# A change to a kernel

A Trainium2 kernel in Tile for eight cores. Each change is traced through the code before it is run; then its result is given, and at the end why.

## The inputs

From the reference program:

~~~python
kernel_name = 'mk_seq_preln_d1_jaxref_r8_9670b2'
~~~

The reference program's inputs, by name, type and shape, before any split over the cores:

~~~text
L0_attn_x: bfloat16 [16, 256, 128]
L0_attn_Wq: bfloat16 [128, 128]
L0_attn_Wk: bfloat16 [128, 128]
L0_attn_Wv: bfloat16 [128, 128]
L0_attn_Wo: bfloat16 [128, 128]
L0_ffn_Wqkv: bfloat16 [6, 128, 3072]
L0_ffn_q_scale: bfloat16 [6, 64]
L0_ffn_k_scale: bfloat16 [6, 64]
L0_ffn_Wo: bfloat16 [6, 1024, 128]
L0_ffn_ln_g: bfloat16 [6, 128]
L0_ffn_ln_b: bfloat16 [6, 128]
L0_ffn_W1: bfloat16 [6, 128, 682]
L0_ffn_b1: bfloat16 [6, 682]
L0_ffn_W2: bfloat16 [6, 341, 128]
L0_ffn_b2: bfloat16 [6, 128]
~~~

## The kernel

This version passes the check below.

~~~python
import contextlib
import math
import ml_dtypes
import numpy as np
from concourse import bass, mybir
from concourse.alu_op_type import AluOpType as Alu
F32 = mybir.dt.float32
BF = mybir.dt.bfloat16
Act = mybir.ActivationFunctionType
AX = mybir.AxisListType
DEPTH = 6
NEG = -1.0e30
def input_shard_spec():
    return {"L0_attn_x": (("core_a", "core_b", "hbm"), None, None)}
def _consts():
    cols = {}
    parts = []
    def add(name, arr):
        a = np.zeros((128, arr.shape[1]), np.float32)
        a[: arr.shape[0]] = arr
        o = sum(p.shape[1] for p in parts)
        cols[name] = (o, arr.shape[1])
        parts.append(a)
    add("ident", np.eye(128))
    add("ones", np.full((128, 128), 1.0 / 128))
    add("center", np.eye(128) - 1.0 / 128)
    p = np.arange(128)
    add("tri", np.where(p[None, :] > p[:, None], NEG, 0))
    E4 = np.zeros((128, 2, 32))
    for which in range(2):
        for half in range(2):
            E4[half * 64:(half + 1) * 64, which, 2 * half + which] = 1
    add("E", E4.reshape(128, 64))
    pm = np.zeros((128, 128))
    pm[p, p ^ 32] = 1
    add("perm", pm)
    m = np.zeros((128, 2, 4, 2, 32), np.float32)
    a = p % 32
    b = np.arange(32)
    m[:, :, :, 0, :] = np.where(b[None, :] < a[:, None], NEG, 0)[:, None, None]
    m[:, :, :, 1, :] = np.where(b[None, :] > a[:, None], NEG, 0)[:, None, None]
    m[:32, 0, :, 0, :] = NEG
    add("lmask", m.reshape(128, 512))
    return np.concatenate(parts, 1).astype(ml_dtypes.bfloat16), cols
def _rope():
    half = np.arange(0, 64, 2, dtype=np.float64)
    inv = 1.0 / 10000.0 ** (half / 64)
    t = np.arange(256, dtype=np.float64)
    fr = t[:, None] * inv[None, :]
    base = (half + 0.4 * 64) / (1.4 * 64)
    power = (t - 128) / 16
    sc = base[None, :] ** power[:, None]
    cos, sin = np.cos(fr), np.sin(fr)
    out = np.zeros((128, 4, 256), np.float32)
    for which in range(2):
        s = sc if which == 0 else 1.0 / sc
        C = np.concatenate([cos * s, cos * s], 1).T
        S = np.concatenate([sin * s, -sin * s], 1).T
        out[:64, 2 * which] = C
        out[64:, 2 * which] = C
        out[:64, 2 * which + 1] = S
        out[64:, 2 * which + 1] = S
    kb = np.full((128, 1), 0.5 * math.log(LNS), np.float32)
    for c in range(4):
        kb[[32 * c, 32 * c + 2]] += math.log(8.0)
    cap = np.full((128, 1), 1e12, np.float32)
    for c in range(4):
        cap[[32 * c, 32 * c + 2]] *= 8.0
    tiny = np.full((128, 1), LNS * 1e-33, np.float32)
    return np.concatenate([out.reshape(128, 1024), kb, cap, tiny], 1).astype(np.float32)
def kernel(tc, ins, outs):
    with contextlib.ExitStack() as es:
        _Kernel(tc, ins, outs, es).run()
CH = [(0, 128), (128, 256), (341, 469), (469, 597), (256, 341), (597, 682)]
LNS = 65536.0
class _Kernel:
    def __init__(self, tc, ins, outs, es):
        self.tc, self.nc, self.ins, self.out = tc, tc.nc, ins, outs[0]
        self.cst = es.enter_context(tc.sbuf_pool(name="cst", bufs=1))
        self.wp = es.enter_context(tc.sbuf_pool(name="wp", bufs=2))
        self.dr = es.enter_context(tc.tile_pool(name="dr", bufs=2, space=bass.MemoryType.DRAM))
        self.ps = es.enter_context(tc.psum_pool(name="ps", bufs=3))
        self.wk = es.enter_context(tc.sbuf_pool(name="wk", bufs=2))
        self.W = {}
        self.cur = 0
        self.last_tab = None
        self.at = [(-1, 0), (-1, 0)]
        self.ready = 0
    def bank(self, tag, name, dt=F32):
        bufs = BANKS[tag]
        return self.ps.tile([128, 512 if dt == F32 else 1024], dt, name="%s_%d" % (name, self.cur), tag="ps_" + tag, bufs=bufs)
    def tab_op(self, ins):
        if self.last_tab is not None:
            self.tc.add_manual_dep(ins.ins, self.last_tab.ins.name, mybir.DependencyInfo(
                mybir.DependencyClass.NoSync, mybir.DependencyReason.DATA), reason="table order")
        self.last_tab = ins
        return ins
    def act(self, *a, **k):
        return self.tab_op(self.nc.scalar.activation(*a, **k))
    def C(self, name, rows=128):
        o, n = self.cc[name]
        return self.cb[:rows, o:o + n]
    def eng(self, e):
        return {"v": self.nc.vector, "p": self.nc.gpsimd, "s": self.nc.scalar}[e]
    def copy(self, e, dst, src):
        if e == "s":
            self.nc.scalar.copy(dst, src)
        else:
            self.eng(e).tensor_copy(dst, src)
    def queue(self, e):
        return {"y": self.nc.sync, "p": self.nc.gpsimd, "s": self.nc.scalar}[e]
    def pc(self, i, l):
        return self.pcol[:, i, l:l + 1]
    def setup(self):
        nc, ins, cst = self.nc, self.ins, self.cst
        cb_np, self.cc = _consts()
        cdram = nc.inline_tensor(cb_np, name="cbf")
        rdram = nc.inline_tensor(_rope(), name="rope")
        self.tab_op(nc.scalar.preload_act_table_set("natural_log_exp_and_others"))
        self.xrow = cst.tile([128, 2, 2, 128], BF, name="xrow")
        self.cb = cst.tile([128, cb_np.shape[1]], BF, name="cb")
        self.w0 = cst.tile([128, 4, 128], BF, name="w0")
        nc.sync.dma_start(self.xrow[:, 0], ins["L0_attn_x"][0, :, :].rearrange("(p i) d -> p i d", i=2))
        nc.scalar.dma_start(self.cb[:, 0:512], cdram[:, 0:512])
        for i, n in enumerate(["Wq", "Wk", "Wv", "Wo"]):
            (nc.sync if i % 2 else nc.scalar).dma_start(self.w0[:, i, :], ins["L0_attn_" + n][:, :])
        nc.sync.dma_start(self.xrow[:, 1], ins["L0_attn_x"][1, :, :].rearrange("(p i) d -> p i d", i=2))
        nc.sync.dma_start(self.cb[:, 512:], cdram[:, 512:])
        prow = cst.tile([6, 64 + 64 + 128 + 128 + 682 + 128], BF, name="prow")
        off = 0
        poff = {}
        for key, src, n in (("qs", "L0_ffn_q_scale", 64), ("ks", "L0_ffn_k_scale", 64), ("g", "L0_ffn_ln_g", 128),
                            ("b", "L0_ffn_ln_b", 128), ("b1", "L0_ffn_b1", 682), ("b2", "L0_ffn_b2", 128)):
            poff[key] = off
            nc.gpsimd.dma_start(prow[:, off:off + n], ins[src][:, :])
            off += n
        self.prow, self.poff = prow, poff
        rope = cst.tile([128, 1027], F32, name="rope")
        self.rope = rope[:, 0:1024].rearrange("p (a b c) -> p a b c", a=2, b=2)
        self.kb = rope[:, 1024:1027]
        self.load_layer(0)
        nc.sync.dma_start(rope[:], rdram[:, :])
        self.load_layer(1)
        self.epsb = cst.tile([128, 1], F32, name="epsb")
        nc.vector.memset(self.epsb[:], 1e-5)
        self.xs = {}
        for b in range(2):
            for k in range(2):
                t = cst.tile([128, 256], BF, name="xs%d%d" % (b, k))
                nc.vector.memset(t[64:128, 0:1], 0.0)
                self.xs[b, k] = t
        self.x1 = [cst.tile([128, 256], F32, name="x1_%d" % b) for b in range(2)]
        self.sres = [cst.tile([128, 256], F32, name="sres%d" % b) for b in range(2)]
        self.mine = [cst.tile([128, 256], BF, name="mine%d" % b) for b in range(2)]
        self.w0T = cst.tile([128, 4, 128], BF, name="w0T")
        self.w0p = cst.tile([128, 2, 16, 32], BF, name="w0p")
        nc.vector.memset(self.w0p[:], 0.0)
    def params(self):
        nc = self.nc
        pst = self.bank("s", "pst")
        self.pcol = self.cst.tile([128, 11, 6], F32, name="pcol")
        self.lnb = self.cst.tile([128, 6], BF, name="lnb")
        specs = [(i, h, k, 0, 64) for i, k in enumerate(("qs", "ks")) for h in (0, 64)]
        specs += [(2, 0, "g", 0, 128), (3, 0, "b", 0, 128), (4, 0, "b2", 0, 128)]
        specs += [(5 + i, 0, "b1", a, b) for i, (a, b) in enumerate(CH)]
        for i, o, k, a, b in specs:
            nc.tensor.matmul(pst[o:o + b - a, i * 6:i * 6 + 6], self.prow[:, self.poff[k] + a:self.poff[k] + b],
                             self.ident[:6, :6], start=True, stop=True)
        nc.vector.tensor_copy(self.pcol[:, 0:9, :], pst[:, 0:54].rearrange("p (a b) -> p a b", b=6))
        nc.vector.tensor_copy(self.pcol[:85, 9:11, :], pst[:85, 54:66].rearrange("p (a b) -> p a b", b=6))
        nc.vector.tensor_copy(self.lnb[:], self.pcol[:, 3, :])
    def load_layer(self, l):
        if l >= DEPTH:
            return
        nc, wp, ins = self.nc, self.wp, self.ins
        q = self.queue(PLACE["wq"] if l > 1 else "y")
        w = {}
        w["qkv"] = wp.tile([128, 3072], BF, name="qkv")
        q.dma_start(w["qkv"][:], ins["L0_ffn_Wqkv"][l, :, :])
        w["o"] = wp.tile([128, 8, 128], BF, name="wo")
        src = ins["L0_ffn_Wo"][l, :, :].rearrange("(g j d) n -> j d g n", g=4, j=4)
        for j in range(4):
            half, k = j // 2, j % 2
            q.dma_start(w["o"][half * 64:half * 64 + 64, k * 4:k * 4 + 4, :], src[j])
        w["1"] = wp.tile([128, 682], BF, name="w1")
        q.dma_start(w["1"][:], ins["L0_ffn_W1"][l, :, :])
        w["2"] = wp.tile([128, 3, 128], BF, name="w2")
        q.dma_start(w["2"][:, 0:2, :], ins["L0_ffn_W2"][l, 0:256, :].rearrange("(c p) n -> p c n", p=128))
        q.dma_start(w["2"][:85, 2, :], ins["L0_ffn_W2"][l, 256:341, :])
        self.W[l] = w
    def prep_layer(self, l, eng):
        if l >= DEPTH:
            return
        self.ready = l + 1
        nc, wp, w = self.nc, self.wp, self.W[l]
        w["tab"] = wp.tile([128, 2, 2, 256], BF, name="tab", bufs=2)
        for i in (1, 0):
            eng.tensor_scalar(w["tab"][:, i], self.rope[:, i], self.pc(i, l), None, Alu.mult)
        w["1g"] = wp.tile([128, 682], BF, name="w1g", bufs=2)
        eng.tensor_scalar(w["1g"][:], w["1"][:], self.pc(2, l), None, Alu.mult)
        pb = self.bank("s", "pb")
        for i, (a, b) in enumerate(CH):
            nc.tensor.matmul(pb[:b - a, i:i + 1], w["1"][:, a:b], self.lnb[:, l:l + 1], start=True, stop=True)
        w["bias"] = wp.tile([128, 6], F32, name="bias")
        nc.vector.tensor_tensor(w["bias"][:, 0:4], pb[:, 0:4], self.pcol[:, 5:9, l], Alu.add)
        nc.vector.tensor_tensor(w["bias"][:85, 4:6], pb[:85, 4:6], self.pcol[:85, 9:11, l], Alu.add)
    def ahead(self):
        n = len(self.W)
        if n < DEPTH and min(self.at) >= (n - 2, len(STEPS) - 1) and self.at[0] >= (n - 1, AHEAD[0]):
            self.load_layer(n)
        n = self.ready
        if 2 <= n < len(self.W) and self.at[0] >= (n - 1, AHEAD[1]):
            self.prep_layer(n, self.eng(PLACE["prep"][2]))
    def layernorm(self, b, src_b, src_sub, out_dt):
        nc, wk = self.nc, self.wk
        pm = self.bank(TAG["pm"], "pm")
        if out_dt == BF:
            nc.tensor.matmul(pm[:, 0:256], self.center, src_b, start=True, stop=True)
            xc = pm[:, 0:256]
        else:
            nc.tensor.matmul(pm[:, 0:256], self.ones, src_b, start=True, stop=True)
            xc = wk.tile([128, 256], out_dt, name="xc%d" % b, bufs=1)
            nc.vector.tensor_tensor(xc[:], src_sub, pm[:, 0:256], Alu.subtract)
        sq = wk.tile([128, 256], BF, name="lnsq%d" % b)
        if out_dt == BF or PLACE["lnsq"][0] == "s":
            nc.scalar.activation(sq[:], xc[:], Act.Square)
        else:
            nc.vector.tensor_tensor(sq[:], xc[:], xc[:], Alu.mult)
        nc.tensor.matmul(pm[:, 256:512], self.ones, sq[:], start=True, stop=True)
        ve = wk.tile([128, 256], F32, name="ve%d" % b, bufs=1)
        self.act(ve[:], pm[:, 256:512], Act.Ln, bias=self.epsb[:])
        rs = wk.tile([128, 256], out_dt, name="rs%s%d" % ("f" if out_dt == F32 else "b", b), bufs=1)
        self.act(rs[:], ve[:], Act.Exp, scale=-0.5)
        return xc, rs
    def shift(self, b, k):
        nc, xs, s = self.nc, self.xs[b, k], self.sres[b]
        self.copy(PLACE["shift"][2 * k], xs[0:64, :], s[0:64, :])
        self.copy(PLACE["shift"][2 * k + 1], xs[64:128, 1:256], s[64:128, 0:255])
        return xs
    def w0_prep(self):
        nc = self.nc
        pw = self.bank("s", "pw", BF)
        for i in range(4):
            nc.tensor.transpose(pw[:, i * 128:(i + 1) * 128], self.w0[:, i, :], self.ident)
        nc.vector.tensor_copy(self.w0T[:], pw[:, 0:512].rearrange("p (a b) -> p a b", a=4))
        nc.vector.tensor_copy(self.w0p[:, :, :, 0:8], self.w0T[:, 0:2, :].rearrange("p a (h d) -> p a h d", d=8))
    def first(self, b):
        nc, wk, ident = self.nc, self.wk, self.ident
        pxt = self.bank("s", "pxt", BF)
        for i in range(2):
            nc.tensor.transpose(pxt[:, i * 128:(i + 1) * 128], self.xrow[:, b, i, :], ident)
        x0 = wk.tile([128, 256], F32, name="x0_%d" % b, bufs=1)
        xb0 = wk.tile([128, 256], BF, name="xb0_%d" % b, bufs=1)
        pv_ = pxt[:, 0:256].rearrange("p (i q) -> p q i", i=2)
        nc.vector.tensor_copy(xb0[:].rearrange("p (q i) -> p q i", i=2), pv_)
        nc.scalar.copy(x0[:].rearrange("p (q i) -> p q i", i=2), pv_)
        yield 1.0
        xc, rs = self.layernorm(b, xb0[:], x0[:], BF)
        xn = wk.tile([128, 256], BF, name="xn0_%d" % b, bufs=1)
        nc.vector.tensor_tensor(xn[:], xc[:], rs[:], Alu.mult)
        yield 1.5
        if b == 0:
            self.w0_prep()
        qkT = wk.tile([128, 2, 4, 256], BF, name="qkT%d" % b, bufs=1, tag="kt%d" % b)
        for g2 in range(2):
            for which in range(2):
                pq = self.bank(TAG["pq"], "pq")
                for k in range(2):
                    g = g2 * 2 + k
                    nc.tensor.matmul(pq[:, k * 256:(k + 1) * 256],
                                     self.w0p[:, which, 4 * g:4 * g + 4, :].rearrange("p a b -> p (a b)"), xn[:],
                                     start=True, stop=True)
                dst = qkT[:, which, 2 * g2:2 * g2 + 2, :].rearrange("p a b -> p (a b)")
                f = 1.0 if which else 1.0 / math.sqrt(8.0)
                if PLACE["qk0"][2 * g2 + which] == "s":
                    nc.scalar.activation(dst, pq[:], Act.Copy, scale=f)
                else:
                    nc.vector.tensor_scalar(dst, pq[:], f, None, Alu.mult)
            yield L0["proj"]
        v9 = wk.tile([128, 2, 16, 9], BF, name="v9_%d" % b, bufs=1)
        nc.gpsimd.memset(v9[:], 1.0)
        pvv = self.bank(TAG["pvv"], "pvv")
        for t in range(2):
            nc.tensor.matmul(pvv[:, t * 128:(t + 1) * 128], xn[:, t * 128:(t + 1) * 128], self.w0T[:, 2, :],
                             start=True, stop=True)
        nc.vector.tensor_copy(v9[:, :, :, 0:8], pvv[:, 0:256].rearrange("p (t h d) -> p t h d", t=2, d=8))
        yield 0.5
        po = self.bank("o", "po0")
        nmx = wk.tile([128, 16, 3], F32, name="nmx%d" % b, bufs=1)
        nm1 = wk.tile([128, 16], F32, name="nm1_%d" % b, bufs=1)
        S, P = {}, {}
        def scores(h):
            s = S[h] = self.bank(TAG["s0"][h % 4], "s0")
            g, j = h // 4, h % 4
            r = slice(32 * j, 32 * j + 8)
            tri2 = self.C("tri").unsqueeze(1).to_broadcast([128, 2, 128])
            nc.tensor.matmul(s[:, 0:512].rearrange("p (a b) -> p a b", b=256)[:, :, 0:128], self.ident, tri2, start=True,
                             stop=False, skip_group_check=True)
            nc.tensor.matmul(s[:, 0:128], qkT[r, 0, g, 0:128], qkT[r, 1, g, 0:128], start=False, stop=False,
                             skip_group_check=True)
            nc.tensor.matmul(s[:, 128:384], qkT[r, 0, g, 128:256], qkT[r, 1, g, 0:256], start=False, stop=True,
                             skip_group_check=True)
            nc.vector.tensor_reduce(nmx[:, h, :], s[:, 0:384].rearrange("p (a b) -> p a b", a=3), AX.X, Alu.max,
                                    negate=True)
            self.eng(PLACE["nm1"][h]).tensor_tensor(nm1[:, h:h + 1], nmx[:, h, 1:2], nmx[:, h, 2:3], Alu.min)
        def soft(h):
            if h % 2 == 0:
                P[h // 2] = wk.tile([128, 1024], BF, name="P0_%d" % b, tag="P%d" % b)[:, 0:768].rearrange("p (a b) -> p a b", a=2)
            p = P[h // 2]
            s = S.pop(h)
            self.act(p[:, h % 2, 0:128], s[:, 0:128], Act.Exp, bias=nmx[:, h, 0:1])
            self.act(p[:, h % 2, 128:384], s[:, 128:384], Act.Exp, bias=nm1[:, h:h + 1])
        def pv(hp):
            p = P.pop(hp)
            ptp = self.bank("s", "ptp", BF)
            for i in range(6):
                nc.tensor.transpose(ptp[:, i * 128:(i + 1) * 128], p[:, i // 3, (i % 3) * 128:(i % 3 + 1) * 128],
                                    ident)
            pt = wk.tile([128, 1280], BF, name="pt0_%d" % b, tag="PT%d" % b)[:, 0:768].rearrange("p (a b) -> p a b", a=2)
            dst = pt.rearrange("p a b -> p (a b)")
            self.copy(PLACE["pt0"][hp], dst, ptp[:, 0:768])
            for k in range(2):
                h = 2 * hp + k
                o0 = po[:, h * 9:h * 9 + 9]
                o1 = po[:, 144 + h * 9:144 + h * 9 + 9]
                nc.tensor.matmul(o0, pt[:, k, 0:128], v9[:, 0, h, :], start=True, stop=True)
                nc.tensor.matmul(o1, pt[:, k, 128:256], v9[:, 0, h, :], start=True, stop=False)
                nc.tensor.matmul(o1, pt[:, k, 256:384], v9[:, 1, h, :], start=False, stop=True)
        d1, d2 = L0["lag"]
        for h in range(16 + d2):
            if h < 16:
                scores(h)
            if d1 <= h < 16 + d1:
                soft(h - d1)
            if h >= d2 and (h - d2) % 2 == 0 and h - d2 < 16:
                pv((h - d2) // 2)
            yield L0["head"]
        aT = wk.tile([128, 256], BF, name="aT%d" % b, bufs=1)
        pat = self.bank("s", "pat", BF)
        rd = wk.tile([128, 2, 16], F32, name="rd0_%d" % b, bufs=1)
        pov = po[:, 0:288].rearrange("p (t h d) -> p t h d", t=2, d=9)
        nc.vector.reciprocal(rd[:], pov[:, :, :, 8])
        ar = wk.tile([128, 2, 16, 8], BF, name="ar0_%d" % b, bufs=1)
        for t in range(2):
            nc.vector.tensor_tensor(ar[:, t], pov[:, t, :, 0:8], rd[:, t].unsqueeze(2).to_broadcast([128, 16, 8]),
                                    Alu.mult)
            nc.tensor.transpose(pat[:, t * 128:(t + 1) * 128], ar[:, t].rearrange("p h d -> p (h d)"), ident)
        nc.vector.tensor_copy(aT[:], pat[:, 0:256])
        yield 1.0
        py0 = self.bank("s", "py0")
        nc.tensor.matmul(py0[:, 0:256], self.w0T[:, 3, :], aT[:], start=True, stop=True)
        x1 = self.x1[b]
        nc.vector.tensor_tensor(x1[:], x0[:], py0[:, 0:256], Alu.add)
        nc.vector.tensor_copy(xb0[:], x1[:])
        yield 1.0
        xc, rs = self.layernorm(b, xb0[:], x1[:], F32)
        nc.vector.tensor_tensor(self.sres[b][:], xc[:], rs[:], Alu.mult)
        yield 1.0
    def layer(self, b, l):
        nc, wk, ident, w = self.nc, self.wk, self.ident, self.W[l]
        qkv, tab = w["qkv"], w["tab"]
        xs = self.shift(b, 0)
        yield 0.5
        kt = wk.tile([128, 8, 256], BF, name="kt%d" % b, bufs=1, tag="kt%d" % b)
        qt = wk.tile([128, 8, 256], BF, name="qt%d" % b, bufs=1)
        raws, sqs, rbs = {}, {}, {}
        def raw(which, c2):
            gp = c2 // 2
            if gp not in sqs:
                sqs[gp] = wk.tile([128, 2, 4, 256], BF, name="sq%d" % b, bufs=1)
            p = self.bank(TAG["pA"], "pA")
            for k in range(2):
                base = 1024 * which + (2 * c2 + k) * 128
                nc.tensor.matmul(p[:, k * 256:(k + 1) * 256], qkv[:, base:base + 128], xs[:], start=True, stop=True)
            a = raws[which, c2] = wk.tile([128, 2, 256], BF, name="a%d" % b, bufs=8)
            self.copy(PLACE["a"][2 * c2 + which], a[:].rearrange("p a b -> p (a b)"), p[:])
            sq = sqs[gp][:, which, 2 * (c2 % 2):2 * (c2 % 2) + 2, :]
            e = PLACE["sq"][2 * c2 + which]
            if e == "s":
                nc.scalar.activation(sq.rearrange("p a b -> p (a b)"), p[:], Act.Square)
            else:
                self.eng(e).tensor_tensor(sq, a[:], a[:], Alu.mult)
        def rr(gp):
            sq = sqs.pop(gp)
            pss = self.bank(TAG["pss"], "pss")
            for which in range(2):
                for c4 in range(4):
                    nc.tensor.matmul(pss[32 * c4:32 * c4 + 32, 0:256], self.C("E")[:, which * 32:which * 32 + 32],
                                     sq[:, which, c4, :], start=(which == 0), stop=(which == 1), skip_group_check=True)
            ln = wk.tile([128, 256], F32, name="lnss%d" % b)
            self.act(ln[:], pss[:, 0:256], Act.Ln, scale=LNS, bias=self.kb[:, 2:3])
            r = wk.tile([128, 256], BF, name="r%d" % b)
            self.act(r[:], ln[:], Act.Exp, scale=-0.5, bias=self.kb[:, 0:1])
            nc.vector.tensor_scalar(r[:], r[:], self.kb[:, 1:2], None, Alu.min)
            rd = self.dr.tile([128, 256], BF, name="rd%d" % b)
            self.queue(PLACE["rq"][0]).dma_start(rd[:], r[:])
            rb = rbs[gp] = wk.tile([128, 4, 2, 256], BF, name="rb%d" % b, bufs=2)
            rv = rd[:].rearrange("(c x w) t -> x c (w t)", x=16, w=2)
            for hh in range(2):
                self.queue(PLACE["rq"][1 + hh]).dma_start(rb[64 * hh:64 * hh + 64].rearrange("p c w t -> p c (w t)"),
                                  rv[hh].unsqueeze(0).to_broadcast([64, 4, 512]))
        def rot(which, c2):
            a = raws.pop((which, c2))
            o = 2 * (c2 % 2)
            rb = rbs[c2 // 2][:, o:o + 2, which, :]
            mode = PLACE["rot"][2 * c2 + which]
            if mode != "o":
                ar = wk.tile([128, 2, 256], BF, name="ar%d" % b, bufs=2)
                self.eng(mode).tensor_tensor(ar[:], a[:], rb, Alu.mult)
                a = ar
            u = wk.tile([128, 2, 2, 256], BF, name="u%d" % b, bufs=3)
            self.eng(PLACE["u"][2 * c2 + which]).tensor_tensor(u[:], a[:].unsqueeze(1).to_broadcast([128, 2, 2, 256]),
                                    tab[:, which].unsqueeze(2).to_broadcast([128, 2, 2, 256]), Alu.mult)
            p = self.bank(TAG["pR"], "pR")
            nc.tensor.matmul(p[:], ident, u[:, 0].rearrange("p a b -> p (a b)"), start=True, stop=False)
            nc.tensor.matmul(p[:], self.C("perm"), u[:, 1].rearrange("p a b -> p (a b)"), start=False, stop=True)
            dst = (qt if which == 0 else kt)[:, 2 * c2:2 * c2 + 2, :]
            if mode != "o":
                nc.scalar.copy(dst.rearrange("p a b -> p (a b)"), p[:])
            else:
                nc.vector.tensor_tensor(dst, rb, p[:].rearrange("p (a b) -> p a b", a=2), Alu.mult)
        v4 = wk.tile([128, 8, 256], BF, name="v4_%d" % b, bufs=1)
        wv = qkv[:, 2048:3072].rearrange("p (g j d) -> p j g d", g=4, j=4)
        def values(w2):
            pv = self.bank(TAG["pv4"], "pv4")
            for wi in range(2):
                for j in range(4):
                    wd = 2 * w2 + wi
                    nc.tensor.matmul(pv[32 * j:32 * j + 32, wi * 256:wi * 256 + 256],
                                     xs[:, 32 * wd:32 * wd + 32], wv[:, j], start=True, stop=True)
            self.copy(PLACE["v4"][w2], v4[:, 2 * w2:2 * w2 + 2, :].rearrange("p a b -> p (a b)"), pv[:])
        Ps, Pns, PTs, Ss = {}, {}, {}, {}
        def s1(gp, half):
            pS = self.bank("s", "pS")
            nc.tensor.matmul(pS[:], ident, self.C("lmask"), start=True, stop=False, skip_group_check=True)
            hp = slice(64 * half, 64 * half + 64)
            for wd in range(8):
                t, gq = wd // 4, wd % 4
                for c4 in range(4):
                    c = 4 * gp + c4
                    col = (t * 4 + c4) * 64
                    o = slice(32 * gq, 32 * gq + 32)
                    lo = 32 if wd == 0 else 0
                    nc.tensor.matmul(pS[o, col + lo:col + 64], qt[hp, c, 32 * wd:32 * wd + 32],
                                     kt[hp, c, 32 * wd - 32 + lo:32 * wd + 32], start=False, stop=False,
                                     skip_group_check=True)
            nm = wk.tile([128, 8], BF, name="nm%d" % b)
            nc.vector.tensor_reduce(nm[:], pS[:].rearrange("p (a b) -> p a b", b=64), AX.X, Alu.max, negate=True)
            Ss[gp, half] = pS, nm
        def s2(gp, half):
            pS, nm = Ss.pop((gp, half))
            if half == 0:
                Ps[gp] = wk.tile([128, 1024], BF, name="P%d" % b, tag="P%d" % b)[:].rearrange("p (x a h b) -> p x a h b", x=2, a=8, h=2)
            P = Ps[gp]
            nc.tensor.matmul(pS[:], ident, nm[:].unsqueeze(2).to_broadcast([128, 8, 64]), start=False, stop=True,
                             skip_group_check=True)
            self.act(P[:, :, :, half, :].rearrange("p x a b -> p a x b"),
                     pS[:].rearrange("p (a x b) -> p a x b", a=8, x=2), Act.Exp)
        def norm(gp, half):
            eng = self.eng(PLACE["pn"][2 * gp + half])
            P = Ps[gp]
            if half == 0:
                Pns[gp] = wk.tile([128, 2, 8, 2, 32], BF, name="Pn%d" % b)
            den = wk.tile([128, 8], F32, name="den%d" % b)
            if PLACE["den"][2 * gp + half] == "v":
                nc.vector.tensor_reduce(den[:], P[:, :, :, half, :].rearrange("p x a b -> p a x b"), AX.XY, Alu.add)
            else:
                pp = wk.tile([128, 8, 32], F32, name="pp%d" % b)
                nc.gpsimd.tensor_tensor(pp[:], P[:, 0, :, half, :], P[:, 1, :, half, :], Alu.add)
                nc.vector.tensor_reduce(den[:], pp[:], AX.X, Alu.add)
            rden = wk.tile([128, 8], F32, name="rden%d" % b)
            nc.vector.reciprocal(rden[:], den[:])
            eng.tensor_tensor(Pns[gp][:, :, :, half, :].rearrange("p x a b -> p a x b"),
                              P[:, :, :, half, :].rearrange("p x a b -> p a x b"),
                              rden[:].unsqueeze(2).unsqueeze(3).to_broadcast([128, 8, 2, 32]), Alu.mult)
        def trans(gp):
            Pn = Pns.pop(gp)
            pT = self.bank("s", "pT", BF)
            PT = wk.tile([128, 1280], BF, name="PT%d" % b, tag="PT%d" % b)
            for x_ in range(2):
                for t in range(2):
                    for gh in range(2):
                        a = (t * 2 + gh) * 2
                        o = gh * 512 + (1 - x_) * 256 + t * 128
                        nc.tensor.transpose(pT[:, o:o + 128], Pn[:, x_, a:a + 2, :, :].rearrange("p a h b -> p (a h b)"),
                                            ident)
            for k in range(2):
                self.copy(PLACE["pt"][2 * gp + k], PT[:, 512 * k:512 * k + 512], pT[:, 512 * k:512 * k + 512]) if PLACE["pt"][2 * gp] != PLACE["pt"][2 * gp + 1] else None
            if PLACE["pt"][2 * gp] == PLACE["pt"][2 * gp + 1]:
                self.copy(PLACE["pt"][2 * gp], PT[:, 0:1024], pT[:])
            PTs[gp] = PT
        OT = wk.tile([128, 2, 4, 256], BF, name="OT%d" % b, bufs=1)
        def pvs(gp):
            PT = PTs.pop(gp)
            pO = [self.bank("o", "pO%d" % k) for k in range(2)]
            for gh in range(2):
                g = 2 * gp + gh
                for wd in range(8):
                    for j in range(4):
                        r = slice(32 * j, 32 * j + 32)
                        st = v4[r, wd, g * 64:g * 64 + 64]
                        po = pO[j % 2][64 * (j // 2):64 * (j // 2) + 64, gh * 256:(gh + 1) * 256]
                        base = gh * 512 + 32 * wd
                        if wd == 7:
                            mv = PT[r, base:base + 32]
                            o_ = po[:, 32 * wd:32 * wd + 32]
                        else:
                            mv = PT[r, base:base + 576].rearrange("p (a k) -> p a k", k=288)[:, :, 0:32]
                            o_ = po[:, 32 * wd:32 * wd + 64].rearrange("p (a k) -> p a k", a=2)
                        nc.tensor.matmul(o_, st, mv, start=(wd == 0 and gh == 0), stop=(wd == 7),
                                         skip_group_check=True)
            for k in range(2):
                self.copy(PLACE["ot"][2 * gp + k], OT[:, k, 2 * gp:2 * gp + 2, :].rearrange("p a b -> p (a b)"), pO[k][:])
        sres = self.sres[b]
        def proj():
            py = self.bank(TAG["py"], "py")
            for i in range(4):
                nc.tensor.matmul(py[:, 0:256], w["o"][:, (i // 2) * 4 + i % 2, :], OT[:, i // 2, i % 2, :], start=(i == 0), stop=False)
            for i in range(4):
                nc.tensor.matmul(py[:, 0:256], w["o"][:, (i // 2) * 4 + 2 + i % 2, :], OT[:, i // 2, 2 + i % 2, :], start=False, stop=(i == 3))
            nc.vector.tensor_tensor(sres[:], sres[:], py[:, 0:256], Alu.add)
        box = {}
        def ln():
            x2 = self.shift(b, 1)
            xc, rs = self.layernorm(b, x2[:], x2[:], BF)
            xn = wk.tile([128, 256], BF, name="xn%d" % b, bufs=1)
            nc.vector.tensor_tensor(xn[:], xc[:], rs[:], Alu.mult)
            box["xn"] = xn
        def ffn1():
            xn = box["xn"]
            hid = wk.tile([128, 3, 256], BF, name="hid%d" % b, bufs=1)
            pags, ges = [], []
            for i, (ia, ig) in enumerate(((0, 2), (1, 3), (4, 5))):
                (a0, a1), (g0, g1) = CH[ia], CH[ig]
                n = a1 - a0
                pag = self.bank(TAG["pag"], "pag")
                nc.tensor.matmul(pag[:n, 256:512], w["1g"][:, g0:g1], xn[:], start=True, stop=True)
                nc.tensor.matmul(pag[:n, 0:256], w["1g"][:, a0:a1], xn[:], start=True, stop=True)
                ge = wk.tile([128, 256], BF, name="ge%d" % b, bufs=3)
                self.act(ge[:n], pag[:n, 256:512], Act.Gelu, bias=w["bias"][:n, ig:ig + 1])
                nc.vector.scalar_tensor_tensor(hid[:n, i, :], pag[:n, 0:256], w["bias"][:n, ia:ia + 1], ge[:n], Alu.add,
                                               Alu.mult)
            self.tab_op(nc.scalar.preload_act_table_set("natural_log_exp_and_others"))
            box["hid"] = hid
        def ffn2():
            hid = box["hid"]
            pf = self.bank(TAG["pf"], "pf")
            for i, n in enumerate((128, 128, 85)):
                nc.tensor.matmul(pf[:, 0:256], w["2"][:n, i, :], hid[:n, i, :], start=(i == 0), stop=(i == 2))
            nc.vector.scalar_tensor_tensor(sres[:], pf[:, 0:256], self.pc(4, l), sres[:], Alu.add, Alu.add)
        do = {"raw": raw, "rr": rr, "val": values, "rot": rot, "s1": s1, "s2": s2, "norm": norm, "trans": trans, "pvs": pvs,
              "proj": proj, "ln": ln, "ffn1": ffn1, "ffn2": ffn2}
        for i, (name, *args, cost) in enumerate(STEPS):
            do[name](*args)
            self.at[b] = (l, i)
            self.ahead()
            yield cost
    def last(self, b):
        nc, wk = self.nc, self.wk
        fin = wk.tile([128, 2, 128], BF, name="fin%d" % b, bufs=1)
        tv = lambda t: t[:].rearrange("p (q i) -> p i q", i=2)
        nc.vector.tensor_tensor(fin[:], tv(self.x1[b]), tv(self.sres[b]), Alu.add)
        pfin = self.bank("s", "pfin", BF)
        for i in range(2):
            nc.tensor.transpose(pfin[:, i * 128:(i + 1) * 128], fin[:, i, :], self.ident)
        nc.vector.tensor_copy(self.mine[b][:], pfin[:, 0:256])
        self.gather(b)
        yield 1.0
    def stream(self, b):
        yield from self.first(b)
        for l in range(DEPTH):
            yield from self.layer(b, l)
        yield from self.last(b)
    def run(self):
        nc, tc = self.nc, self.tc
        self.setup()
        self.ident, self.ones, self.center = self.C("ident"), self.C("ones"), self.C("center")
        def extra(g):
            first = True
            n = 0
            for c in g:
                yield c
                n += 1
                if n == L0["prep"][0]:
                    self.params()
                if n == L0["prep"][1]:
                    self.prep_layer(0, self.eng(PLACE["prep"][0]))
                if n == L0["prep"][2]:
                    self.prep_layer(1, self.eng(PLACE["prep"][1]))
        streams = [extra(self.stream(0)), self.stream(1)]
        t = [0.0, OFFSET]
        while streams[0] is not None or streams[1] is not None:
            b = min((i for i in range(2) if streams[i] is not None), key=lambda i: t[i])
            try:
                self.cur = b
                t[b] += next(streams[b])
            except StopIteration:
                streams[b] = None
    def gather(self, b):
        nc, tc = self.nc, self.tc
        every = self.cst.tile([128, 8, 256], BF, name="every%d" % b)
        with tc.collective(replica_groups=[list(range(8))], shared_outs=[every[:]], sems=1) as col:
            (recv,) = col.sems
            col.remote_dma_broadcast_einops(every[:], self.mine[b][:], remote_sem=recv, repeat="R p f -> S p R f")
            col.wait_inc(recv, 16, acquire=[every[:]])
        nc.sync.dma_start(self.out[:, :, :].rearrange("(r s) (p i) d -> s p r (i d)", s=2, i=2)[b], every[:])
OFFSET = 8.0
L0 = {"proj": 1.0, "head": 1.0, "lag": (2, 4), "prep": (14, 14, 14)}
AHEAD = [12, 20]
TAG = {"pm": "u", "pq": "u", "pvv": "u", "pA": "u", "pss": "u", "pR": "u", "pv4": "u", "py": "u", "pag": "u", "pf": "u",
       "s0": "uuuu"}
BANKS = {"u": 3, "s": 2, "o": 2, "w": 1}
PLACE = {"shift": "vvvv", "a": "ssssssss", "sq": "svsvsvsv", "u": "vvvvvvpp", "v4": "ssss", "pt": "vvvv", "ot": "ssss",
         "rq": "yyy", "wq": "y", "pn": "pppv",
         "rot": "oooooooo", "qk0": "svsv", "nm1": "v" * 16, "pt0": "vvsvvsvv", "prep": "vpp", "lnsq": "ss", "den": "vvvv"}
STEPS = [
    ("raw", 1, 0, 1.2), ("raw", 0, 0, 1.2), ("raw", 1, 1, 1.2), ("raw", 0, 1, 1.2), ("rr", 0, 0.0),
    ("raw", 1, 2, 1.2), ("raw", 0, 2, 1.2), ("raw", 1, 3, 1.2), ("raw", 0, 3, 1.2), ("rr", 1, 0.0),
    ("val", 0, 0.8), ("val", 1, 0.8), ("rot", 1, 0, 1.2), ("rot", 0, 0, 1.2), ("rot", 1, 1, 1.2), ("rot", 0, 1, 1.2),
    ("s1", 0, 0, 0.0), ("rot", 1, 2, 1.2), ("s1", 0, 1, 0.0), ("s2", 0, 0, 0.0), ("rot", 0, 2, 1.2), ("s2", 0, 1, 0.0),
    ("norm", 0, 0, 0.0), ("rot", 1, 3, 1.2), ("norm", 0, 1, 0.0), ("rot", 0, 3, 1.2), ("trans", 0, 0.8),
    ("s1", 1, 0, 0.0), ("s1", 1, 1, 0.0), ("val", 2, 1.0), ("s2", 1, 0, 0.0), ("val", 3, 1.0), ("s2", 1, 1, 0.0),
    ("norm", 1, 0, 1.0), ("pvs", 0, 1.0), ("norm", 1, 1, 1.0), ("trans", 1, 1.0), ("pvs", 1, 1.0),
    ("proj", 1.0), ("ln", 1.0), ("ffn1", 1.5), ("ffn2", 1.0),
]
~~~

## The check

Each version is built for the chip and then run in the instruction-level simulator with its race detector on. The run must end, and the outputs must be finite and agree with the reference within bounds. A version can fail by a data race, a semaphore race, a deadlock, NaN or inf, wrong values, a read of memory that it has not written, or a refusal by the build. The simulator fills memory that was never written with NaN and refuses most reads of bytes that still belong to an earlier tile. Tile gives a tile its slot at its first write; tiles of one tag take their slots in the order in which the code first writes them, while other ready work may be reordered; a deadlock over slots is found when the kernel is built. The race detector takes semaphore waits and drains, with what follows from them, as order. Queue order serves between TensorE's matmuls and transposes, except in the row-tile case below; on another engine it does not order a compute instruction's write after an earlier compute instruction's read, whatever the distance. It also counts as data races, when nothing orders them, two engines on one PSUM bank and 32-partition quadrant, reads included; two matmuls from different row tiles of one tiling mode into one bank and quadrant; and two Pool instructions in which different Q7 cores both read or both write the same 16 partitions, the cores being counted from each operand's start partition. A wait on an engine's compute instruction covers its earlier compute instructions. Most reads of SBUF or PSUM bytes last written under another tensor's name are refused, padding included.

## Change 1, to the kernel above

~~~diff
--- before.py
+++ after.py
@@ -289,20 +289,23 @@
         nmx = wk.tile([128, 16, 3], F32, name="nmx%d" % b, bufs=1)
         nm1 = wk.tile([128, 16], F32, name="nm1_%d" % b, bufs=1)
         S, P = {}, {}
-        def scores(h):
-            s = S[h] = self.bank(TAG["s0"][h % 4], "s0")
-            g, j = h // 4, h % 4
-            r = slice(32 * j, 32 * j + 8)
+        def scores(h0):
             tri2 = self.C("tri").unsqueeze(1).to_broadcast([128, 2, 128])
-            nc.tensor.matmul(s[:, 0:512].rearrange("p (a b) -> p a b", b=256)[:, :, 0:128], self.ident, tri2, start=True,
-                             stop=False, skip_group_check=True)
-            nc.tensor.matmul(s[:, 0:128], qkT[r, 0, g, 0:128], qkT[r, 1, g, 0:128], start=False, stop=False,
-                             skip_group_check=True)
-            nc.tensor.matmul(s[:, 128:384], qkT[r, 0, g, 128:256], qkT[r, 1, g, 0:256], start=False, stop=True,
-                             skip_group_check=True)
-            nc.vector.tensor_reduce(nmx[:, h, :], s[:, 0:384].rearrange("p (a b) -> p a b", a=3), AX.X, Alu.max,
-                                    negate=True)
-            self.eng(PLACE["nm1"][h]).tensor_tensor(nm1[:, h:h + 1], nmx[:, h, 1:2], nmx[:, h, 2:3], Alu.min)
+            hs = (h0, h0 + 1)
+            for h in hs:
+                s = S[h] = self.bank(TAG["s0"][h % 4], "s0")
+                nc.tensor.matmul(s[:, 0:512].rearrange("p (a b) -> p a b", b=256)[:, :, 0:128], self.ident, tri2, start=True,
+                                 stop=False, skip_group_check=True)
+            for lo, hi, q in ((0, 128, 0), (128, 384, 128)):
+                for h in hs:
+                    g, j = h // 4, h % 4
+                    r = slice(32 * j, 32 * j + 8)
+                    nc.tensor.matmul(S[h][:, lo:hi], qkT[r, 0, g, q:q + 128], qkT[r, 1, g, 0:hi - lo], start=False,
+                                     stop=(lo > 0), skip_group_check=True)
+            for h in hs:
+                nc.vector.tensor_reduce(nmx[:, h, :], S[h][:, 0:384].rearrange("p (a b) -> p a b", a=3), AX.X, Alu.max,
+                                        negate=True)
+                self.eng(PLACE["nm1"][h]).tensor_tensor(nm1[:, h:h + 1], nmx[:, h, 1:2], nmx[:, h, 2:3], Alu.min)
         def soft(h):
             if h % 2 == 0:
                 P[h // 2] = wk.tile([128, 1024], BF, name="P0_%d" % b, tag="P%d" % b)[:, 0:768].rearrange("p (a b) -> p a b", a=2)
@@ -328,7 +331,7 @@
                 nc.tensor.matmul(o1, pt[:, k, 256:384], v9[:, 1, h, :], start=False, stop=True)
         d1, d2 = L0["lag"]
         for h in range(16 + d2):
-            if h < 16:
+            if h < 16 and h % 2 == 0:
                 scores(h)
             if d1 <= h < 16 + d1:
                 soft(h - d1)
@@ -550,10 +553,13 @@
             nc.vector.scalar_tensor_tensor(sres[:], pf[:, 0:256], self.pc(4, l), sres[:], Alu.add, Alu.add)
         do = {"raw": raw, "rr": rr, "val": values, "rot": rot, "s1": s1, "s2": s2, "norm": norm, "trans": trans, "pvs": pvs,
               "proj": proj, "ln": ln, "ffn1": ffn1, "ffn2": ffn2}
-        for i, (name, *args, cost) in enumerate(STEPS):
+        for i, (name, *args, cost) in enumerate((STEPS, STEPS1)[b]):
             do[name](*args)
             self.at[b] = (l, i)
             self.ahead()
+            if WARM and i % WARM[0] == 0:
+                nc.tensor.matmul(self.bank("w", "warm")[:, 0:WARM[1]], self.ident, self.C("lmask")[:, 0:WARM[1]], start=True, stop=True,
+                                 skip_group_check=True)
             yield cost
     def last(self, b):
         nc, wk = self.nc, self.wk
@@ -623,3 +629,5 @@
     ("norm", 1, 0, 1.0), ("pvs", 0, 1.0), ("norm", 1, 1, 1.0), ("trans", 1, 1.0), ("pvs", 1, 1.0),
     ("proj", 1.0), ("ln", 1.0), ("ffn1", 1.5), ("ffn2", 1.0),
 ]
+STEPS1 = list(STEPS)
+WARM = ()
~~~

### Trace

**Step 1. Hunks in order.**
- `scores`: takes `h0` and works on two heads. It takes two PSUM tiles of tag `ps_u` (`TAG["s0"]` is "uuuu", `BANKS["u"]` is 3), issues both mask matmuls, then the q·k matmuls alternating between the heads, then the reductions into `nmx` and `nm1`.
- Head loop: `scores(h)` is called on even `h` only. `soft` and `pv` keep their places.
- `layer`: the steps come from `(STEPS, STEPS1)[b]`. A matmul into a tile of tag `ps_w` is issued when `WARM` is truthy.
- Globals: `STEPS1 = list(STEPS)` and `WARM = ()`.

**Step 2. Globals and layer loop.** `WARM` is an empty tuple, so `if WARM and ...` stops before `WARM[0]` and no "w" bank is ever taken. PSUM use stays at 3 + 2 + 2 = 7 of 8 banks. `STEPS1` equals `STEPS`, so the layer streams do the same as before, and `ahead` compares against the same length.

**Step 3. Shapes of the new q·k matmuls.** The pairs are (lo, hi, q) = (0, 128, 0) and (128, 384, 128).
- First: `qkT[r,0,g,0:128]` against `qkT[r,1,g,0:128]` into columns 0:128.
- Second: `qkT[r,0,g,128:256]` against `qkT[r,1,g,0:256]` into 128:384.

Both are the old operands. `stop=(lo > 0)` gives False, then True, as before. For h0 = 14, `hs` is (14, 15), so h stays inside 16 and g is 3.

**Step 4. Do different row tiles meet in one bank?** With h0 = 0, head 0 reads rows 0:8 and head 1 reads rows 32:40. They are different row tiles issued back to back. The Trainium skill's PSUM page warns that two TensorE writes from different row tiles into one bank and quadrant collide. Here head 0 writes `S[0]` and head 1 writes `S[1]`, two live tiles of `ps_u`, each a whole 2 KiB bank. Within one bank the writes are the K=128 mask matmul and then two matmuls of one row tile, in the order they had before. The mask matmul is the only one with `start=True` in its bank, so the other head's bits are in another bank and untouched. This place is sound.

**Step 5. Reductions.** `nmx[:, h, :]` and `nm1[:, h:h+1]` are written for both heads on VectorE, each before the matching `soft`. `soft(h)` runs at iteration h + 2, after the pair that holds h. `S.pop(h)` finds its key: heads 0 and 1 are put in at iteration 0 and popped at iterations 2 and 3.

**Step 6. Slots of `ps_u` within stream 0.** At iteration 2, `scores(2)` takes `S[2]` and `S[3]` while `soft(0)` and `soft(1)` are not yet written in the code. `S[0]`, `S[1]`, `S[2]` fill three slots, and `S[3]` has to wait for the release of `S[0]`, hence for `soft(0)`. Is that a cycle? `soft(0)` needs `nmx`, `nm1` and the earlier table operations. None of those needs `S[3]`, so the scheduler can bring `soft(0)` forward. Stream 0 alone gets through.

**Step 7. What else orders the activations?** `act` goes through `tab_op`, which adds a dependency of each such ScalarE instruction on `self.last_tab`. `self.last_tab` is shared by both streams, so all Ln and Exp activations keep code order. The tag `ps_u` is shared as well, and its first writes keep code order. Two such orders can close a cycle if a table operation written early reads a `ps_u` tile whose slot waits on a table operation written later. The candidate is `layernorm`, whose `pm` (`TAG["pm"]` is "u") is read by `self.act(ve[:], pm[:, 256:512], Act.Ln, ...)` in the same segment.

**Step 8. Interleaving by hand.** `t = [0.0, 8.0]`; `min` takes stream 0 on a tie. Stream 0's segments start at:
- 0 (transposes, +1.0), 1.0 (layernorm, +1.5), 2.5 and 3.5 (projection, +1.0 each), 4.5 (values, +0.5);
- head 0 at 5, head 1 at 6, head 2 at 7, head 3 at 8 (tie, stream 0), giving t[0] = 9.

Stream 1 then runs its first segment at 8. It uses only `pxt` of tag "s", and t[1] = 9. The tie at 9 goes to stream 0: head 4, giving t[0] = 10. Stream 1 at 9 then runs `layernorm`, with `pm`.

The `extra` wrapper does nothing before n = 14, so it does not alter these times.

**Step 9. Slot state at that `pm`.** Order of `ps_u` first writes near it: ..., `S[2]`, `S[3]` (iteration 2), `S[4]`, `S[5]` (iteration 4), then stream 1's `pm`. Activations written so far for stream 0: `soft(0)` at iteration 2, `soft(1)` at 3, `soft(2)` at 4. Still unwritten: `soft(3)`, `soft(4)`, `soft(5)`. So `S[3]`, `S[4]`, `S[5]` hold all three slots when `pm` wants one.

**Step 10. Can one be freed first?** The earliest release needed is one of those three, and each needs its own `soft`.
- `soft(3)` is written in iteration 5, at t = 10, after stream 1's layernorm. By `tab_op` its Exp depends on that layernorm's `rs` Exp, which depends on its Ln.
- The Ln reads `pm[:, 256:512]`, written by a matmul on `sq`, which is the Square of `pm`, which the center matmul first writes.
- That first write needs a slot, hence `soft(3)`, `soft(4)` or `soft(5)`.

The later two are further down the same chain. The cycle is closed. `pm` cannot overtake `S[5]` either, because first writes of one tag keep code order.

**Step 11. Check against the passing version.** After iteration 4 there, `scores(4)` has taken only `S[4]`, so the tiles without a written `soft` are `S[3]` and `S[4]`. `pm` takes the third slot, its Ln and Exp run, and `soft(3)` follows. The pair call raises the count from two to three after every even iteration, exactly the number of slots, and the layernorm falls after an even one.

**Step 12. Forecast.** Operands, banks and row tiles are in order, and the `WARM` and `STEPS1` additions are inert. The slot cycle between stream 1's first layernorm `pm` and stream 0's `soft(3)` does not depend on timing, because both orders are fixed by the code. It should be found while the kernel is built, as a deadlock over the slots of `ps_u`.

Verdict before the run: it deadlocks (chance of passing: 4 in 100).

### Result

The version deadlocked.

~~~text
concourse.bass_interp.DeadlockException: Deadlock detected!
Tile pm_1_289 (needed by I-290, InstMatmult from kernel.py::218) is waiting for a slot of tag 'ps_u' of pool 'ps' (bufs=3); all of that tag's slots are held by s0_0_237, s0_0_259, s0_0_261.
Tile qkv_2153 (needed by I-2154, InstDMACopy from kernel.py::179) is waiting for a slot of tag 'qkv' (without tag= or offset=, a tile's tag is its name) of pool 'wp' (bufs=2); all of that tag's slots are held by qkv_128, qkv_141.
Tile wo_2155 (needed by I-2156, InstDMACopy from kernel.py::184) is waiting for a slot of tag 'wo' (without tag= or offset=, a tile's tag is its name) of pool 'wp' (bufs=2); all of that tag's slots are held by wo_130, wo_143.
Tile w1_2160 (needed by I-2161, InstDMACopy from kernel.py::186) is waiting for a slot of tag 'w1' (without tag= or offset=, a tile's tag is its name) of pool 'wp' (bufs=2); all of that tag's slots are held by w1_135, w1_148.
Tile w2_2162 (needed by I-2163, InstDMACopy from kernel.py::188) is waiting for a slot of tag 'w2' (without tag= or offset=, a tile's tag is its name) of pool 'wp' (bufs=2); all of that tag's slots are held by w2_137, w2_150.
If the tiles on a line above must be live at the same time, raise bufs= for their tag or give some of them another tag.
Core 0, ins I-292, InstActivation from kernel.py::226 deadlocked waiting for instruction I-290, InstMatmult from kernel.py::218 to complete in instruction I-292
Core 0, ins I-293, InstMatmult from kernel.py::229 deadlocked waiting for instruction I-292, InstActivation from kernel.py::226 to complete in instruction I-293
Core 0, ins I-295, InstActivation from kernel.py::99 deadlocked waiting for instruction I-293, InstMatmult from kernel.py::229 to complete in instruction I-295
Core 0, ins I-295, InstActivation from kernel.py::99 deadlocked waiting for instruction I-292, InstActivation from kernel.py::226 to start in instruction I-295
[cut]
~~~

## Trying a fix

Steps 9 and 10 found it: `pm_1_289` waits in `ps_u` (bufs=3) behind `s0_0_237`, `s0_0_259`, `s0_0_261`, which are `S[3]`, `S[4]`, `S[5]`. Calling `soft(h - 1)` after each pair leaves two and keeps the bank for "w" free.

~~~diff
--- before.py
+++ after.py
@@ -612,5 +612,5 @@
         nc.sync.dma_start(self.out[:, :, :].rearrange("(r s) (p i) d -> s p r (i d)", s=2, i=2)[b], every[:])
 OFFSET = 8.0
-L0 = {"proj": 1.0, "head": 1.0, "lag": (2, 4), "prep": (14, 14, 14)}
+L0 = {"proj": 1.0, "head": 1.0, "lag": (1, 4), "prep": (14, 14, 14)}
 AHEAD = [12, 20]
 TAG = {"pm": "u", "pq": "u", "pvv": "u", "pA": "u", "pss": "u", "pR": "u", "pv4": "u", "py": "u", "pag": "u", "pf": "u",
~~~

With lag 1, iteration 4 writes `soft(3)`, so only `S[4]` and `S[5]` wait and `pm` has the third slot. The same count covers stream 0's later layernorm. `P[m + 2]` is first written at iteration 2m + 5, after `pv(m)` at 2m + 4, so two `P` slots suffice. PSUM stays at 7 banks. The remaining risk is another crossing of slot and table order between the streams; the hand count finds none. Chance of passing: 90 in 100.

The patched version passed the check.

The pass confirms that the slot cycle is gone and that the check finds no second fault behind it; the patched version was not run on a chip. The patch cures the fault and keeps the paired calls. It gives up one iteration of distance between each head's `scores` and its `soft`. `BANKS["u"] = 4` is another place: it fills the 8 banks while `WARM` is empty, but leaves none for tag `w`. That was not run.

## Why change 1 failed

The deciding rule joins two orders: the code's `tab_op` chain over both streams, and Tile's ordered first writes per tag. Before the change, one bank per call with lag 2 left at most two scores tiles of one stream waiting between its iterations, so a `layernorm` of the other stream always found a third slot. The printed waits for `qkv`, `wo`, `w1` and `w2` are follow-ons: layers 0 and 1 hold both slots and cannot finish.

On a chip. The build stops while the instructions are being ordered, so no program exists and nothing reaches a chip.

The trace in hindsight. The forecast was right. Steps 9 and 10 decided it, and the pass with lag 1 bears them out. Step 11 is false where it says the count rises "from two to three after every even iteration": after iteration 0 it rises from one to two, and after iteration 16 it stays at one; two to three holds for 2 to 14. The iteration that matters, 4, is counted correctly. The result settles the doubt of step 7, whether the shared activation order closes a cycle.

To carry over. When a change takes several slots of one tag per call, count the tiles whose releasing instruction is not yet written at each switch between interleaved streams. Then check whether an order shared by the streams, such as `tab_op` here, puts that release behind the next user of the tag.
